# A change to a kernel

A Trainium2 kernel in raw Bass. Each change is traced through the code before it is run; then its result is given, and at the end why.

## The inputs

From the reference program:

~~~python
kernel_name = 'mk_adaln_d1_jaxref_r4_392f64'
~~~

The reference program's inputs, by name, type and shape:

~~~text
L0_attn_x: float32 [8, 512, 256]
L0_attn_gamma_h: float32 [256]
L0_attn_wq_h: float32 [256, 512]
L0_attn_wkv_h: float32 [256, 1024]
L0_attn_wo_h: float32 [512, 256]
L0_attn_ln_g: float32 [256]
L0_attn_ln_b: float32 [256]
L0_attn_wqkv_l: float32 [256, 1536]
L0_attn_wo_l: float32 [512, 256]
L0_attn_rt_q: float32 [256]
L0_attn_rt_kv: float32 [256]
L0_ffn_W_fc: float32 [1024, 256]
L0_ffn_W_proj: float32 [256, 1024]
L0_c: float32 [8, 256]
L0_wmod: float32 [256, 1536]
~~~

## The kernel

This version passes the check below. Parts that the changes do not touch are left out, as marked.

~~~python
from contextlib import ExitStack
import numpy as np
import concourse.bass as bass
from concourse import mybir
F32 = mybir.dt.float32
F32R = mybir.dt.float32r
BF16 = mybir.dt.bfloat16
I32 = mybir.dt.int32
ALU = mybir.AluOpType
ACT = mybir.ActivationFunctionType
AX = mybir.AxisListType
P = 128
B, N, D = 8, 512, 256
H, DH = 8, 64
INNER = H * DH
W = 64
SEL = 256
F = 4 * D
STEPS = 5
T = N // P
KD = D // P
PAIRS = H // 2
NW = N // W
FT = F // P
WF_HIGH = 3 * KD
LOW_PARTS = 3 * KD + 1
LIGHT = PAIRS * T
HEAVY = PAIRS * (SEL // P)
SLOTS = LIGHT + HEAVY
# ... lines 30 to 80 stand in the diff
}
BANKED = {s: [u for u in units if u[0] != "YA"] for s, units in SEGMENTS.items()}
# ... lines 83 to 103 left out
    bank, before = i % BANKS, i // BANKS
# ... lines 105 to 113 left out
        half, f = divmod(i, FT)
        return f, slice(half * N // 2, (half + 1) * N // 2)
    return i, slice(0, N)
def norm_tokens(segment, i):
    half, k = divmod(i, KD)
    tiles = half_tiles(half if segment == "tail" else None)
    return k, tiles, slice(tiles.start * P, tiles.stop * P)
def half_tiles(half):
    return range(T) if half is None else range(half * T // 2, (half + 1) * T // 2)
def score_columns(s, part):
# ... lines 124 to 126 left out
    return (W if m == 0 and part == 0 else 0), (2 * W if m == T - 1 and part == 1 else 3 * W)
def probs_columns(s, part):
    lo, hi = score_columns(s, part)
    first = part * SEL if s >= LIGHT else (1 - part) * 3 * W
    return slice(first + lo, first + hi)
def probs_buffer(s):
    return s % T if s < LIGHT else (1, 2, T)[(s - LIGHT) % 3]
def adaln_block_kernel(nc, x, gamma_h, wq_h, wkv_h, wo_h, ln_g, ln_b, wqkv_l, wo_l, rt_q, rt_kv,
                       w_fc, w_proj, c, wmod, out):
    with ExitStack() as ctx:
        def sb(name, shape, dt=F32):
            return ctx.enter_context(nc.sbuf_tensor(name, shape, dt))
        def sem(name):
            return ctx.enter_context(nc.semaphore(name))
# ... lines 141 to 143 left out
        ident = sb("ident", [P, P])
# ... lines 145 to 159 left out
        xa = sb("xa", [P, T, D])
        h1 = sb("h1", [P, T, D])
        hn = sb("hn", [P, T, D])
        bn6 = sb("bn6", [P, 3, T, 6])
        mv = sb("mv", [P, 3, T, 2])
        veps = sb("veps", [P, 4, T])
        rstd = sb("rstd", [P, 4, T])
# ... lines 167 to 170 left out
        xT = [sb(f"xT{i}", [P, KD, N], F32R) for i in range(2)]
# ... lines 172 to 182 left out
        probs = sb("probs", [P, T + 1, 2 * SEL])
        probsT = sb("probsT", [P, 512])
        row_min = sb("row_min", [P, 3, 2])
        row_sum = sb("row_sum", [P, 3, 2])
        row_inv = sb("row_inv", [P, 3, 2])
# ... lines 188 to 195 left out
        gate_a = sb("gate_a", [P, D])
        gate_b = sb("gate_b", [P, D])
# ... lines 198 to 205 stand in the diff
        lg = hid[:, 0, :].rearrange("p (a d) -> p a d", a=2)
# ... lines 207 to 221 left out
        ps_scores = ctx.enter_context(nc.psum_tensor("ps_scores", [P, 2, 512], F32))
# ... lines 223 to 232 left out
        x_loaded = sem("x_loaded")
# ... lines 234 to 252 left out
        inv_ready = sem("inv_ready")
        probs_ready = sem("probs_ready")
        pT_ready = sem("pT_ready")
        pT_copied = sem("pT_copied")
        oT_ready = sem("oT_ready")
        oT_copied = sem("oT_copied")
        ln_chain = sem("ln_chain")
# ... lines 260 to 272 left out
        xT_high = sem("xT_high")
# ... lines 274 to 280 left out
        lx_loaded = sem("lx_loaded")
        gate_a_loaded = sem("gate_a_loaded")
        gate_b_loaded = sem("gate_b_loaded")
        lx_ready = sem("lx_ready")
# ... lines 285 to 287 left out
        x2_ready = sem("x2_ready")
        d_chain = sem("d_chain")
        z3_ready = sem("z3_ready")
        h2_high = sem("h2_high")
# ... lines 292 to 301 left out
        final_ready = sem("final_ready")
        waits_passed = sem("waits_passed")
        out_stored = sem("out_stored")
        def wait_drained(eng, segment, b, *units):
            last = {}
            for u in sorted(units, key=BANKED[segment].index):
                bank, before = bank_use(segment, b, u)
                last[bank] = before + 1
            for bank, count in last.items():
                eng.wait_ge(drained[bank], count)
        def mlp_weight(part, unit):
# ... lines 313 to 315 left out
            return wprojT[part][:, 2 * i:2 * i + 2, :].rearrange("p a n -> p (a n)")
        def low_made_of(segment, b, i):
# ... lines 318 to 323 stand in the diff
            squared, square = (hid_squared, hid_square[:, cols]) if low is hid_low else \
# ... lines 325 to 327 left out
            wait_drained(eng, segment, b, ("FC", i))
# ... lines 329 to 338 left out
        def final(eng, n, half):
            sp2 = spikes[:, half, :].rearrange("p (t d) -> p t d", t=2)
            eng.wait_ge(gate_b_loaded, 16 * n + 16)
            eng.wait_ge(y_free, 2 * n + half + 3)
# ... lines 343 to 349 stand in the diff
        @block.sync
        def _(sp):
# ... lines 352 to 388 left out
            def load_sorted(segment, n):
                sp.wait_ge(scattered, 128 * n + 128)
                seal_waits(sp)
                if segment != "start":
                    wait_drained(sp, segment, n - 1, ("HT", 1))
# ... lines 394 to 396 left out
            def store(n, half):
# ... lines 398 to 406 stand in the diff
            def iteration(segment, b, first=False, last=False):
                if not last:
                    sp.wait_ge(xT_high, 2 * b + 2)
                    sp.dma_start(xa[:, :, :], batch(x, b + 1)).then_inc(x_loaded, 16)
# ... lines 411 to 413 left out
                if not first:
# ... lines 415 to 420 stand in the diff
                else:
                    wait_drained(sp, segment, b, ("WP", 3))
# ... lines 423 to 428 stand in the diff
            load_sorted("start", 0)
            iteration("first", 0, first=True)
            for b in range(1, B - 1):
                iteration("loop", b)
# ... lines 433 to 439 stand in the diff
        @block.gpsimd
        def _(pool):
            pool.memset(ident[:, :], 0.0).then_inc(consts_made, 1)
# ... lines 443 to 459 left out
            def rstd1(n):
                pool.wait_ge(mv1_ready, n + 1)
                seal_waits(pool)
                rstd_of(0, pool_chain, 5 * n + 1).then_inc(rstd1_ready, 1)
# ... lines 464 to 484 left out
            def scatter(segment, n, r, t):
                if t == 0:
                    wait_drained(pool, segment, n - 1, ("RK", r))
                    pool.wait_ge(hn_ready, n + 1)
                    if not (isinstance(n, int) and n == 0):
                        pool.wait_ge(sorted_loaded, 32 * n)
                    seal_waits(pool)
                pool.indirect_dma_start(out=sorted_rows[r], out_offset=bass.IndirectOffsetOnAxis(
                    ap=rank[:, r, t:t + 1], axis=0), in_=hn[:, t, :], in_offset=None).then_inc(scattered, 16)
# ... lines 494 to 499 left out
            def gather(n, last, in_tail=False):
                pool.wait_ge(rank_saved, n + 1)
# ... lines 502 to 507 stand in the diff
                    pool.indirect_dma_start(out=gathered[:, t, :], out_offset=None, in_=routed_out,
                                            in_offset=bass.IndirectOffsetOnAxis(ap=rank_kept[:, t:t + 1], axis=0)
                                            ).then_inc(there, 16)
            def rstd3(n, half=None):
                count = n + 1 + (half or 0)
                pool.wait_ge(mv3_ready, count)
                seal_waits(pool)
                rstd_of(2, pool_chain3, count, half_tiles(half)).then_inc(rstd3_ready, 1)
            def low_part(segment, b, k):
                wait_drained(pool, segment, b, ("ZT", k))
# ... lines 518 to 527 stand in the diff
                    if segment != "tail" or i % 2 == 0:
# ... lines 529 to 560 stand in the diff
            rstd2(0)
            norm_rows("start", 0)
            pool.wait_ge(low_made, KD)
            pool.memset(probs[:, 0, :], 0.0).then_inc(zeros_made, 1)
# ... lines 565 to 569 left out
            iteration("first", 0, first=True)
# ... lines 571 to 581 stand in the diff
            act.dma_start(ln_cols[:, 0, :], ln_g.rearrange("(k p) -> p k", p=P), allow_slow_non_contiguous=True).then_inc(small_loaded, 16)
# ... lines 583 to 585 left out
            act.activation(silu[:, 1, :], silu[:, 0, :], ACT.Exp, scale=-1.0).then_inc(exp_c, 1)
# ... lines 587 to 663 left out
            def exp_step(n, s):
                act.wait_ge(min_ready, n + 1)
                if isinstance(n, int) and n == 0:
                    act.wait_ge(zero_rows_stored, 16)
                    act.wait_ge(zeros_made, 2)
                for part in range(2):
# ... lines 670 to 683 stand in the diff
                if not (isinstance(n, int) and n == 0):
                    act.wait_ge(oT_ready, n)
                if s < LIGHT:
                    act.activation(probsT[:, 0:6 * W].rearrange("p (i c n) -> p c i n", i=3, c=2),
                                   ps_pT[:, :, 0:3 * W].rearrange("p c (i n) -> p c i n", i=3),
                                   ACT.Copy).then_inc(pT_copied, 1)
                else:
                    act.activation(probsT[:, :].rearrange("p (c n) -> p c n", c=2), ps_pT,
                                   ACT.Copy).then_inc(pT_copied, 1)
            def iteration(segment, b, first=False, last=False):
                for s in range(SLOTS):
                    n = SLOTS * b + s
# ... lines 696 to 708 stand in the diff
            exp_step(1, 1)
            normalize(0, 0)
            iteration("first", 0, first=True)
# ... lines 712 to 718 stand in the diff
        def _(pe):
# ... lines 720 to 731 left out
            def unit(segment, b, u):
# ... lines 733 to 758 left out
                elif kind in ("HQ", "HK"):
                    r = 0 if kind == "HQ" else 1
                    if i == 0:
                        pe.wait_ge(hT_high, 2 * b + 1 + r)
                        if bank_use(segment, b, u)[0] != bank_use(segment, b, ("HT", r))[0]:
                            wait_drained(pe, segment, b, ("HT", r))
                    w = wq_r if kind == "HQ" else wkv_r
                    for j in range(2):
                        c0 = (2 * i + j) * P
                        ins = split_product(ps[:, j * SEL:(j + 1) * SEL], lambda p, k, cc: w[p][:, k, cc],
                                            slice(c0, c0 + P), lambda p, k, cc: hT[p][:, r, k, cc], slice(0, SEL))
# ... lines 770 to 782 stand in the diff
                elif kind == "ZT":
# ... lines 784 to 786 left out
                elif kind == "Z3":
                    k, tiles, _ = norm_tokens(segment, i)
# ... lines 789 to 813 left out
                elif kind == "FC":
                    if i == 0:
                        pe.wait_ge(h2_high, 2 * b)
                        pe.wait_ge(h2_low, 2 * b)
                    if i == FT:
                        pe.wait_ge(h2_high, 2 * b + KD)
# ... lines 820 to 826 stand in the diff
                f, tokens = chunk_tokens(segment, i)
# ... lines 828 to 838 left out
            def scores(segment, b, n, s):
# ... lines 840 to 842 left out
                if s < LIGHT:
# ... lines 844 to 849 stand in the diff
                        w = h ^ c
                        lo, hi = score_columns(s, w)
# ... lines 852 to 865 left out
            def turn(n, s):
                pe.wait_ge(probs_ready, n + 1)
                if not (isinstance(n, int) and n == 0):
                    pe.wait_ge(pT_copied, n)
                for i in range(3 if s < LIGHT else 4):
                    for c in range(2):
                        run = (i - 1) % 3 if s < LIGHT else i ^ 2 * c
                        rows = slice(c * W, (c + 1) * W)
                        ins = pe.transpose(ps_pT[:, c, i * W:(i + 1) * W],
                                           probs[rows, probs_buffer(s), run * P:(run + 1) * P], ident[rows, rows])
                ins.then_inc(pT_ready, 1)
            def attend(segment, b, n, s):
                pe.wait_ge(pT_copied, n + 1)
                if n > 0:
                    pe.wait_ge(oT_copied, n)
                pe.wait_ge(exp_ready, min(n + 4, SLOTS * B))
                halves = [slice(i * W, (i + 1) * W) for i in range(2)]
                if s < LIGHT:
# ... lines 884 to 887 left out
                    cols = [slice(p * P + h * DH, p * P + (h + 1) * DH) for h in range(2)]
# ... lines 889 to 898 left out
                else:
# ... lines 900 to 903 left out
                    cols = [slice(p * P + h * DH, p * P + (h + 1) * DH) for h in range(2)]
# ... lines 905 to 909 left out
            def iteration(segment, b, first=False, last=False):
# ... lines 911 to 922 stand in the diff
            pe.wait_ge(silu_ready, 1)
# ... lines 924 to 953 left out
            wait_drained(pe, "start", -1, *PROJECTED_AHEAD)
            iteration("first", 0, first=True)
# ... lines 956 to 990 stand in the diff
                for t in range(T):
                    ins = dve.scalar_tensor_tensor(out=h1[:, t, :], in0=xa[:, t, :], scalar=rstd[:, 0, t:t + 1],
                                                   in1=mod_a[:, 1, :], op0=ALU.mult, op1=ALU.add)
                ins.then_inc(h1_ready, 1)
            def stats2(n):
                dve.wait_ge(h1_ready, n + 1)
                for t in range(T):
                    ins = dve.bn_stats(bn6[:, 1, t, :], h1[:, t, :])
                ins.then_inc(ln_chain, 1)
                dve.wait_ge(ln_chain, 3 * n + 3)
                seal_waits(dve)
                for t in range(T):
                    ins = dve.bn_aggr(mv[:, 1, t, :], bn6[:, 1, t, :])
                ins.then_inc(mv2_ready, 1)
            def router_scores(n, r):
                if isinstance(n, int) and n == 0 and r == 0:
                    dve.wait_ge(small_loaded, 80)
                if r == 1:
                    dve.wait_ge(score_ready, 2 * n + 1)
                for t in range(T):
                    ins = dve.tensor_tensor_reduce(products[:, t, :], h1[:, t, :], router[:, r, :], 1.0, 0.0,
                                                   ALU.mult, ALU.add, score[:, r, t:t + 1])
                ins.then_inc(score_ready, 1)
            def second_norm(n):
                dve.wait_ge(mv2_ready, n + 1)
                dve.wait_ge(rstd2_ready, n + 1)
                for t in range(T):
                    ins = dve.tensor_scalar(xa[:, t, :], h1[:, t, :], mv[:, 1, t, 0:1], rstd[:, 1, t:t + 1],
                                            ALU.subtract, ALU.mult)
                ins.then_inc(z_ready, 1)
            def compare(segment, n, r, tiles=range(T)):
# ... lines 1022 to 1033 left out
                                                   in1=later[:, :], op0=ALU.is_equal, op1=ALU.mult)
                if tiles.stop == T:
# ... lines 1036 to 1042 stand in the diff
                if kind == "Z3":
                    dve.wait_ge(highs, KD * n + i + 1)
# ... lines 1045 to 1065 stand in the diff
                for t in half_tiles(half):
                    ins = dve.bn_aggr(mv[:, 2, t, :], bn6[:, 2, t, :])
                ins.then_inc(mv3_ready, 1)
            def third_norm(n, half=None):
                count = n + 1 + (half or 0)
# ... lines 1071 to 1077 stand in the diff
                n = b - 1
# ... lines 1079 to 1081 left out
                if step == 1:
                    dve.wait_ge(hid_used, FT * n + chunks)
# ... lines 1084 to 1086 left out
                dve.wait_ge(lif_chain, done + step - 1)
                dve.scalar_tensor_tensor(out=spk, in0=yh, scalar=THRESHOLDS[step - 1], in1=spk, op0=ALU.is_gt,
                                         op1=ALU.add).then_inc(y_free if step == STEPS else lif_chain, 1)
            def minimum(n, s):
# ... lines 1091 to 1106 stand in the diff
                dst, (p, m) = (loT, divmod(s, T)) if s < LIGHT else (hoT, divmod(s - LIGHT, SEL // P))
                dve.tensor_reduce(dst[:, p, m * P:(m + 1) * P], ps_oT.rearrange("p g n -> p n g"), AX.X,
                                  ALU.add).then_inc(oT_copied, 1)
            def unit(segment, b, u):
                kind, i = u
                if kind in ("WF", "WP"):
                    ps, free = drain(segment, b, u)
# ... lines 1114 to 1116 left out
                elif kind in ("V", "NV", "HV"):
                    if segment == "start":
                        dve.wait_ge(mod_stored, 32)
                    ps, free = drain(segment, b, u)
                    dve.tensor_copy(v_r[:, i, :] if kind == "HV" else v[:, i, :], ps[:, :]).then_inc(free, 1)
                elif kind == "HT":
                    ps, free = drain(segment, b, u)
# ... lines 1124 to 1128 left out
                    ins.then_inc(free, 1)
                elif kind == "RK":
                    ps, free = drain(segment, b, u)
# ... lines 1132 to 1145 stand in the diff
            def routed_weights(k):
                dve.wait_ge(high_made, KD + 1 + 2 * k)
                dve.tensor_tensor(wq_r[1][:, k, :], raw_wq[:, k, :], wq_r[0][:, k, :].bitcast(F32),
                                  ALU.subtract).then_inc(low_made, 1)
# ... lines 1150 to 1196 stand in the diff
            step = [0]
            def link(ins):
                step[0] += 1
                ins.then_inc(setup_chain, 1)
                dve.wait_ge(setup_chain, step[0])
# ... lines 1202 to 1207 left out
            ps, free = drain("setup", 0, ("SC", 0))
# ... lines 1209 to 1258 left out
            iteration("first", 0, first=True)
# ... lines 1260 to 1279 stand in the diff
                square_low(dve, "tail", B, FT + 2 * s - 1)
# ... lines 1281 to 1284 left out
            dve.wait_ge(final_ready, 2 * B)
# ... lines 1286 to 1303 left out
~~~

## The check

Each version is built for the chip and then run in the instruction-level simulator with its race detector on. The run must end, and the outputs must be finite and agree with the reference within bounds. A version can fail by a data race, a semaphore race, a deadlock, NaN or inf, wrong values, a read of memory that it has not written, or a refusal by the build. The simulator fills memory that was never written with NaN and refuses most reads of bytes that still belong to an earlier tile. The race detector takes semaphore waits and drains, with what follows from them, as order. Queue order serves between TensorE's matmuls and transposes, except in the row-tile case below; on another engine it does not order a compute instruction's write after an earlier compute instruction's read, whatever the distance. It also counts as data races, when nothing orders them, two engines on one PSUM bank and 32-partition quadrant, reads included; two matmuls from different row tiles of one tiling mode into one bank and quadrant; and two Pool instructions in which different Q7 cores both read or both write the same 16 partitions, the cores being counted from each operand's start partition. A wait on an engine's compute instruction covers its earlier compute instructions. Most reads of SBUF or PSUM bytes last written under another tensor's name are refused, padding included.

## Change 1, to the kernel above

~~~diff
--- before.py
+++ after.py
@@ -30,51 +30,78 @@
 SCALE = DH ** -0.5
 BANKS = 2
 SLOT_UNITS = {
-    0: [("HT", 0), ("V", 3)],
-    1: [("HO", 0), ("HO", 1)],
-    2: [("HT", 1), ("Q", 2)],
-    3: [("HV", 1)],
-    4: [("K", 2)],
+    0: [("HT", 0), ("K", 1), ("HT", 1)],
+    1: [("V", 3), ("HO", 0)],
+    2: [("HO", 1)],
+    3: [("Q", 2)],
+    4: [("K", 2), ("LO", 3)],
     5: [("Q", 3)],
     6: [("K", 3)],
-    7: [("HV", 0), ("Z3", 0), ("Z3", 1)],
-    8: [("FC", 0), ("FC", 1)],
-    9: [("HQ", 0), ("FC", 2), ("YA", 0)],
-    10: [("FC", 3), ("YA", 1), ("SR", 0)],
-    11: [("FC", 4), ("YA", 2)],
-    12: [("FC", 5), ("YA", 3), ("HK", 0)],
-    13: [("RK", 0), ("FC", 6), ("YA", 4), ("SR", 1)],
-    14: [("FC", 7), ("YA", 5)],
-    15: [("YA", 6), ("ZT", 0)],
-    16: [("YA", 7), ("ZT", 1), ("RK", 1)],
-    17: [("HQ", 1), ("HK", 1)],
-    18: [("LO", 0), ("NQ", 0)],
-    19: [("LO", 1), ("NK", 0)],
-    20: [("LO", 2), ("NV", 0)],
-    21: [("LO", 3), ("NQ", 1)],
-    22: [("NV", 1), ("NK", 1)],
-    23: [("NV", 2)],
+    7: [("HV", 1)],
+    8: [("HV", 0)],
+    9: [("Z3", 0), ("Z3", 1), ("HQ", 0)],
+    10: [("HK", 0), ("FC", 0)],
+    11: [("FC", 1), ("SR", 0)],
+    12: [("FC", 2), ("YA", 0)],
+    13: [("FC", 3), ("YA", 1)],
+    14: [("FC", 4), ("YA", 2), ("RK", 0), ("SR", 1)],
+    15: [("FC", 5), ("YA", 3)],
+    16: [("HQ", 1), ("FC", 6), ("YA", 4)],
+    17: [("HK", 1), ("FC", 7), ("YA", 5)],
+    18: [("YA", 6), ("ZT", 0), ("ZT", 1), ("RK", 1)],
+    19: [("YA", 7), ("NQ", 0)],
+    20: [("NK", 0), ("NV", 0)],
+    21: [("LO", 0), ("NV", 1)],
+    22: [("LO", 1), ("NQ", 1)],
+    23: [("LO", 2), ("NV", 2)],
 }
-FIRST_UNITS = {8: [("WF", 0), ("WF", 1)], 9: [("WF", 2)], 10: [("WF", 3), ("WP", 0)], 11: [("WP", 1)],
-               12: [("WP", 2)], 13: [("WP", 3)]}
+LAST_ORDER = [*range(LIGHT // 2), *range(LIGHT, SLOTS)] + [p * T + m for m in range(T) for p in (2, 3)]
+LAST_UNITS = {
+    0: [("HT", 0), ("K", 1), ("HT", 1)],
+    1: [("V", 3), ("HO", 0), ("HO", 1)],
+    2: [("HQ", 0)],
+    3: [("HK", 0), ("LO", 3)],
+    4: [("HV", 1)],
+    5: [("HQ", 1)],
+    6: [("HK", 1)],
+    7: [("HV", 0)],
+    8: [("Z3", 0), ("Z3", 1)],
+    9: [("FC", 0), ("Q", 2)],
+    10: [("FC", 1), ("K", 2)],
+    11: [("FC", 2), ("YA", 0)],
+    12: [("FC", 3), ("YA", 1)],
+    13: [("Q", 3), ("FC", 4), ("YA", 2)],
+    14: [("K", 3)],
+    15: [("FC", 5), ("YA", 3)],
+    16: [("FC", 6), ("YA", 4)],
+    17: [("FC", 7), ("YA", 5)],
+    18: [("HX", 0), ("HX", 1)],
+    19: [("YA", 6), ("YA", 7)],
+    20: [("LX", 0)],
+    22: [("LX", 1)],
+}
+FIRST_UNITS = {8: [("WF", 0)], 9: [("WF", 1)], 10: [("WF", 2)], 11: [("WF", 3), ("WP", 0)], 12: [("WP", 1)],
+               13: [("WP", 2), ("WP", 3)]}
 FIRST_WEIGHTS = [u for units in FIRST_UNITS.values() for u in units]
-MLP_UNITS = ("HO", "Z3", "FC", "YA")
-NEXT_UNITS = ("ZT", "SR", "RK", "NQ", "NK", "NV")
-PROJECTED_AHEAD = [("NQ", 1), ("NK", 1), ("NV", 0), ("NV", 1), ("NV", 2)]
+EARLIER_UNITS = [(k, i) for k in ("HO", "Z3", "FC", "YA") for i in range(FT)] + [("LO", T - 1)]
+PROJECTED_AHEAD = [("NQ", 1), ("NV", 0), ("NV", 1), ("NV", 2)]
 def slot_units(slot, first, last):
-    units = [u for u in SLOT_UNITS[slot]
-             if not (first and u[0] in MLP_UNITS) and not (last and u[0] in NEXT_UNITS)]
+    if last:
+        return LAST_UNITS.get(slot, [])
+    units = [u for u in SLOT_UNITS[slot] if not (first and u in EARLIER_UNITS)]
     return units + FIRST_UNITS.get(slot, []) if first else units
+def slot_at(position, last):
+    return LAST_ORDER[position] if last and 0 <= position < SLOTS else position % SLOTS
 def iteration_units(first, last):
     return [u for s in range(SLOTS) for u in slot_units(s, first, last)]
 SEGMENTS = {
     "setup": [("SC", 0), ("MB", 0), ("MC", 0)] + [("MR", i) for i in range(3)],
     "start": [("ZT", 0), ("ZT", 1), ("SR", 0), ("NQ", 0), ("NK", 0), ("RK", 0), ("NV", 0), ("SR", 1), ("NV", 1),
-              ("NQ", 1), ("NV", 2), ("RK", 1), ("NK", 1)],
+              ("NQ", 1), ("NV", 2), ("RK", 1)],
     "first": iteration_units(True, False),
     "loop": iteration_units(False, False),
     "last": iteration_units(False, True),
-    "tail": [("HO", 0), ("HO", 1), ("Z3", 0), ("Z3", 1), ("FC", 0), ("FC", 1), ("FC", 2), ("YA", 0),
+    "tail": [("LX", 2), ("LX", 3), ("Z3", 0), ("Z3", 1), ("FC", 0), ("FC", 1), ("FC", 2), ("YA", 0),
              ("Z3", 2), ("Z3", 3)]
             + [u for i in range(3, 2 * FT) for u in (("FC", i), ("YA", i - 2))]
             + [("YA", 2 * FT - 2), ("YA", 2 * FT - 1)],
@@ -198,8 +225,10 @@
         lx = sb("lx", [P, T, D])
         gathered = hn
         x2 = sb("x2", [P, T, D])
-        h2T = xT
+        x2_last = h1
+        lg_last = xa
         hT = [sb(f"hT{i}", [P, 2, KD, SEL], F32R) for i in range(2)]
+        hT_whole = [t[:, :, :, :].rearrange("p r k n -> p (r k n)").rearrange("p (k n) -> p k n", k=KD) for t in hT]
         hid = sb("hid", [P, 3, N])
         hid_parts = [sb(f"hid_parts{i}", [P, 2, N], F32R) for i in range(2)]
         hid_relu = hid[:, 0:2, :]
@@ -318,6 +347,14 @@
             if segment != "tail":
                 return hid_low, FT * (b - 1) + i + 1
             return (tail_low, i // 2 + 1) if i % 2 else (hid_low, FT * (B - 1) + i // 2 + 1)
+        def h2T(segment):
+            return hT_whole if segment == "last" else xT
+        def light_batch(segment, b, u):
+            if u[0] == "LX":
+                return B - 1
+            return b - 1 if u == ("LO", T - 1) else b
+        def x2_rows(n):
+            return x2_last if n == B - 1 else x2
         def square_low(eng, segment, b, i):
             _, cols = chunk_tokens(segment, i)
             low, count = low_made_of(segment, b, i)
@@ -343,7 +380,7 @@
             eng.tensor_tensor(sp2, sp2, gate_b[:, :].unsqueeze(1).to_broadcast([P, 2, D]),
                               ALU.mult).then_inc(out_chain, 1)
             eng.wait_ge(out_chain, 2 * n + half + 1)
-            eng.tensor_tensor(sp2, sp2, x2[:, 2 * half:2 * half + 2, :], ALU.add).then_inc(final_ready, 1)
+            eng.tensor_tensor(sp2, sp2, x2_rows(n)[:, 2 * half:2 * half + 2, :], ALU.add).then_inc(final_ready, 1)
         def seal_waits(eng):
             eng.sem_inc(waits_passed, 1)
         block = ctx.enter_context(nc.Block())
@@ -398,9 +435,9 @@
                 sp.wait_ge(final_ready, 2 * n + half + 2)
                 sp.dma_start(batch(out, n)[:, 2 * half:2 * half + 2, :],
                              spikes[:, half, :].rearrange("p (t d) -> p t d", t=2)).then_inc(out_stored, 16)
-            def store_ho(segment, b):
+            def store_ho(segment, b, kind="HO"):
                 for t in range(2):
-                    wait_drained(sp, segment, b, ("HO", t))
+                    wait_drained(sp, segment, b, (kind, t))
                     seal_waits(sp)
                 sp.dma_start(routed_out[N - SEL:N, :].rearrange("(t p) d -> p t d", p=P),
                              ho).then_inc(ho_stored, 16)
@@ -415,6 +452,7 @@
                     sp.wait_ge(final_ready, 2 * b - 1)
                     sp.dma_start(gate_b[:, :], mod_row(b - 1, 3, 4)).then_inc(gate_b_loaded, 16)
                     store_ho(segment, b)
+                    wait_drained(sp, segment, b, ("LO", 3))
                 sp.dma_start(gate_a[:, :], mod_row(b, 2, 3)).then_inc(gate_a_loaded, 16)
                 if not first:
                     sp.wait_ge(x2_ready, b)
@@ -423,6 +461,8 @@
                 sp.dma_start(lx[:, :, :], batch(x, b)).then_inc(lx_loaded, 16)
                 if not last:
                     load_sorted(segment, b + 1)
+                if last:
+                    store_ho(segment, b, "HX")
                 if not first:
                     store(b - 1, 0)
                     store(b - 1, 1)
@@ -433,7 +473,6 @@
             iteration("last", B - 1, last=True)
             sp.wait_ge(final_ready, 2 * B - 1)
             sp.dma_start(gate_b[:, :], mod_row(B - 1, 3, 4)).then_inc(gate_b_loaded, 16)
-            store_ho("tail", B)
             store(B - 1, 0)
             store(B - 1, 1)
             sp.wait_ge(out_stored, 32 * B + 16)
@@ -502,6 +541,8 @@
                 pool.wait_ge(ho_stored, 16 * n + 16)
                 if not last:
                     pool.wait_ge(scattered, 128 * n + 256)
+                if in_tail:
+                    wait_drained(pool, "last", n, ("Z3", 0), ("Z3", 1))
                 seal_waits(pool)
                 for t in range(T):
                     there = tail_gathered if in_tail and t >= T // 2 else rows_gathered
@@ -518,10 +559,13 @@
                 pool.wait_ge(xT_high, 2 * b + k + 3)
                 pool.tensor_tensor(xT[1][:, k, :], full[:, k, :], xT[0][:, k, :].bitcast(F32),
                                    ALU.subtract).then_inc(xT_low, 1)
-            def add_x(segment, b, t):
-                pool.wait_ge(lx_loaded, 16 * b + 16)
-                wait_drained(pool, segment, b, ("LO", t))
-                pool.tensor_tensor(lx[:, t, :], lx[:, t, :], lg[:, t % 2, :], ALU.add).then_inc(lx_ready, 1)
+            def add_x(segment, b, u):
+                kind, t = u
+                n = light_batch(segment, b, u)
+                rows = lg_last[:, t, :] if kind == "LX" else lg[:, t % 2, :]
+                pool.wait_ge(lx_loaded, 16 * n + 16)
+                wait_drained(pool, segment, b, u)
+                pool.tensor_tensor(lx[:, t, :], lx[:, t, :], rows, ALU.add).then_inc(lx_ready, 1)
             def unit(segment, b, u):
                 kind, i = u
                 if kind == "FC":
@@ -529,32 +573,34 @@
                         square_low(pool, segment, b, i)
                 elif kind == "ZT":
                     low_part(segment, b, i)
-                elif kind == "LO":
-                    add_x(segment, b, i)
+                elif kind in ("LO", "LX"):
+                    add_x(segment, b, u)
             def iteration(segment, b, first=False, last=False):
                 for s in range(SLOTS):
                     for u in slot_units(s, first, last):
                         unit(segment, b, u)
+                    if not last and s == 3:
+                        rstd1(b + 1)
                     if not first:
                         if s == 3:
                             gather(b - 1, last)
-                        if s == 5:
+                        if s == (6 if last else 7):
                             rstd3(b - 1)
-                        if s == 20:
+                        if last and s == 19:
+                            gather(b, True, in_tail=True)
+                        if s == 23:
                             final(pool, b - 1, 0)
                     if s == 3:
                         save_rank(b)
                     if not last:
-                        if s == 2:
-                            rstd1(b + 1)
-                        if s == 7:
+                        if s == 10:
                             rstd2(b + 1)
-                        if s == 8:
+                        if s == 11:
                             norm_rows(segment, b + 1)
-                        if 14 <= s < 14 + T:
-                            scatter(segment, b + 1, 0, s - 14)
-                        if 17 <= s < 17 + T:
-                            scatter(segment, b + 1, 1, s - 17)
+                        if 15 <= s < 15 + T:
+                            scatter(segment, b + 1, 0, s - 15)
+                        if 18 <= s < 18 + T:
+                            scatter(segment, b + 1, 1, s - 18)
                 if not first:
                     final(pool, b - 1, 1)
             rstd1(0)
@@ -571,11 +617,13 @@
             for b in range(1, B - 1):
                 iteration("loop", b)
             iteration("last", B - 1, last=True)
-            gather(B - 1, True, in_tail=True)
-            for half in range(2):
-                rstd3(B - 1, half)
+            rstd3(B - 1, 0)
+            add_x("tail", B, ("LX", 2))
+            add_x("tail", B, ("LX", 3))
+            rstd3(B - 1, 1)
             for u in SEGMENTS["tail"]:
-                unit("tail", B, u)
+                if u[0] != "LX":
+                    unit("tail", B, u)
             final(pool, B - 1, 0)
         @block.scalar
         def _(act):
@@ -670,14 +718,14 @@
                     lo, hi = score_columns(s, part)
                     ins = act.activation(probs[:, probs_buffer(s), probs_columns(s, part)],
                                          ps_scores[:, part, lo:hi], ACT.Exp,
-                                         bias=row_min[:, s % 3, part:part + 1], scale=-1.0,
-                                         accum_out=row_sum[:, s % 3, part:part + 1])
+                                         bias=row_min[:, n % 3, part:part + 1], scale=-1.0,
+                                         accum_out=row_sum[:, n % 3, part:part + 1])
                 ins.then_inc(exp_ready, 1)
             def normalize(n, s):
                 act.wait_ge(inv_ready, n + 1)
                 for part in range(2):
                     rows = probs[:, probs_buffer(s), probs_columns(s, part)]
-                    ins = act.activation(rows, rows, ACT.Identity, scale=row_inv[:, s % 3, part:part + 1])
+                    ins = act.activation(rows, rows, ACT.Identity, scale=row_inv[:, n % 3, part:part + 1])
                 ins.then_inc(probs_ready, 1)
             def copy_pT(n, s):
                 act.wait_ge(pT_ready, n + 1)
@@ -696,13 +744,13 @@
                     if first and s in (1, 2):
                         routed_weights(s - 1)
                     if not (first and s == 0):
-                        copy_pT(n - 1, (s - 1) % SLOTS)
+                        copy_pT(n - 1, slot_at(s - 1, last))
                     if not (last and s + 2 >= SLOTS):
-                        exp_step(n + 2, (s + 2) % SLOTS)
+                        exp_step(n + 2, slot_at(s + 2, last))
                     for u in slot_units(s, first, last):
                         unit(segment, b, u)
                     if not (last and s + 1 >= SLOTS):
-                        normalize(n + 1, (s + 1) % SLOTS)
+                        normalize(n + 1, slot_at(s + 1, last))
             for u in SEGMENTS["start"]:
                 unit("start", -1, u)
             exp_step(0, 0)
@@ -712,7 +760,7 @@
             for b in range(1, B - 1):
                 iteration("loop", b)
             iteration("last", B - 1, last=True)
-            copy_pT(SLOTS * B - 1, SLOTS - 1)
+            copy_pT(SLOTS * B - 1, LIGHT - 1)
             for u in SEGMENTS["tail"]:
                 unit("tail", B, u)
         @block.tensor
@@ -770,13 +818,14 @@
                 elif kind == "HV":
                     ins = split_product(ps[:, :], lambda p, k, cc: hT[p][:, 1, k, cc], slice(i * P, i * P + P),
                                         lambda p, k, cc: wkv_r[p][:, k, cc], slice(INNER, 2 * INNER))
-                elif kind == "LO":
-                    pe.wait_ge(oT_copied, SLOTS * b + LIGHT)
+                elif kind in ("LO", "LX"):
+                    slots = SLOTS * light_batch(segment, b, u)
+                    pe.wait_ge(oT_copied, slots + (LAST_ORDER.index(LIGHT - T + i) + 1 if kind == "LX" else LIGHT))
                     for p in range(PAIRS):
                         ins = pe.matmul(ps[:, 0:D], loT[:, p, i * P:(i + 1) * P], wo_light[:, p, :],
                                         start=(p == 0), stop=(p == PAIRS - 1))
-                elif kind == "HO":
-                    pe.wait_ge(oT_copied, SLOTS * b)
+                elif kind in ("HO", "HX"):
+                    pe.wait_ge(oT_copied, SLOTS * b if kind == "HO" else SLOTS * b + LAST_ORDER.index(SLOTS - 1) + 1)
                     for p in range(PAIRS):
                         ins = pe.matmul(ps[:, 0:D], hoT[:, p, i * P:(i + 1) * P], wo_heavy[:, p, :],
                                         start=(p == 0), stop=(p == PAIRS - 1))
@@ -820,7 +869,7 @@
                         pe.wait_ge(h2_low, 2 * b + KD)
                     f, cols = chunk_tokens(segment, i)
                     ins = split_product(ps[:, cols], lambda p, k, cc: wfcT[p][:, k, cc], slice(f * P, f * P + P),
-                                        lambda p, k, cc: h2T[p][:, k, cc], cols)
+                                        lambda p, k, cc: h2T(segment)[p][:, k, cc], cols)
                 ins.then_inc(full_bank, 1)
             def project(segment, b, i):
                 n = FT * (b - 1) + i
@@ -844,6 +893,8 @@
                     p, m = divmod(s, T)
                     if s == 0:
                         wait_drained(pe, segment, b, ("NQ", 0), ("NK", 0))
+                    if m == 0 and p == 1:
+                        wait_drained(pe, segment, b, ("K", 1))
                     if m == 0 and p > 1:
                         wait_drained(pe, segment, b, ("Q", p), ("K", p))
                     for h, c in ((0, 0), (1, 1), (1, 0), (0, 1)):
@@ -911,12 +962,12 @@
                 for s in range(SLOTS):
                     n = SLOTS * b + s
                     if not (last and s + 2 >= SLOTS):
-                        scores(segment, b, n + 2, (s + 2) % SLOTS)
+                        scores(segment, b, n + 2, slot_at(s + 2, last))
                     for u in slot_units(s, first, last):
                         unit(segment, b, u)
-                    turn(n, s)
+                    turn(n, slot_at(s, last))
                     if not (first and s == 0):
-                        attend(segment, b, n - 1, (s - 1) % SLOTS)
+                        attend(segment, b, n - 1, slot_at(s - 1, last))
                 if not last:
                     wait_drained(pe, segment, b, *PROJECTED_AHEAD)
             pe.wait_ge(consts_made, 6)
@@ -956,35 +1007,41 @@
             for b in range(1, B - 1):
                 iteration("loop", b)
             iteration("last", B - 1, last=True)
-            attend("tail", B, SLOTS * B - 1, SLOTS - 1)
+            unit("tail", B, ("LX", 2))
+            attend("tail", B, SLOTS * B - 1, LIGHT - 1)
             for u in SEGMENTS["tail"]:
-                unit("tail", B, u)
+                if u != ("LX", 2):
+                    unit("tail", B, u)
         @block.vector
         def _(dve):
             def drain(segment, b, unit):
                 bank, before = bank_use(segment, b, unit)
                 dve.wait_ge(filled[bank], before + 1)
                 return ps_unit[bank], drained[bank]
-            def stats1(n):
-                dve.wait_ge(x_loaded, 16 * n + 16)
-                for t in range(T):
+            def stats1(n, tiles=range(T)):
+                if tiles.start == 0:
+                    dve.wait_ge(x_loaded, 16 * n + 16)
+                for t in tiles:
                     ins = dve.bn_stats(bn6[:, 0, t, :], xa[:, t, :])
+                if tiles.stop < T:
+                    return
                 ins.then_inc(ln_chain, 1)
                 dve.wait_ge(ln_chain, 3 * n + 1)
                 seal_waits(dve)
                 for t in range(T):
                     ins = dve.bn_aggr(mv[:, 0, t, :], bn6[:, 0, t, :])
                 ins.then_inc(mv1_ready, 1)
-            def center(n):
-                if isinstance(n, int) and n == 0:
+            def center(n, tiles=range(T)):
+                if n == 0:
                     wait_drained(dve, "setup", 0, ("MB", 0))
-                else:
+                elif tiles.start == 0:
                     dve.wait_ge(mod_a_loaded, 16 * n)
                 dve.wait_ge(mv1_ready, n + 1)
-                for t in range(T):
+                for t in tiles:
                     ins = dve.scalar_tensor_tensor(out=xa[:, t, :], in0=xa[:, t, :], scalar=mv[:, 0, t, 0:1],
                                                    in1=mod_a[:, 0, :], op0=ALU.subtract, op1=ALU.mult)
-                ins.then_inc(ln_chain, 1)
+                if tiles.stop == T:
+                    ins.then_inc(ln_chain, 1)
             def modulate(n):
                 dve.wait_ge(ln_chain, 3 * n + 2)
                 dve.wait_ge(rstd1_ready, n + 1)
@@ -1036,7 +1093,7 @@
                     ins.then_inc(compared, 1)
             def high_part(segment, b, unit):
                 kind, i = unit
-                n, highs, parts = (b + 1, xT_high, xT) if kind == "ZT" else (b - 1, h2_high, h2T)
+                n, highs, parts = (b + 1, xT_high, xT) if kind == "ZT" else (b - 1, h2_high, h2T(segment))
                 k, _, cols = norm_tokens(segment, i)
                 wait_drained(dve, segment, b, unit)
                 dve.tensor_copy(parts[0][:, k, cols], full[:, k, cols]).then_inc(highs, 1)
@@ -1045,21 +1102,26 @@
                     dve.tensor_tensor(parts[1][:, k, cols], full[:, k, cols], parts[0][:, k, cols].bitcast(F32),
                                       ALU.subtract).then_inc(h2_low, 1)
             def add_rows(n, half=None):
-                dve.wait_ge(lx_ready, T * n + T)
+                dve.wait_ge(lx_ready, T * n + half_tiles(half).stop)
                 if half is None:
                     dve.wait_ge(rows_gathered, 64 * n + 64)
                 elif half == 0:
                     dve.wait_ge(rows_gathered, 64 * n + 32)
                 else:
                     dve.wait_ge(tail_gathered, 32)
-                dve.wait_ge(final_ready, 2 * n + 1)
+                if half is None:
+                    dve.wait_ge(final_ready, 2 * n + 1)
                 ts = slice(half_tiles(half).start, half_tiles(half).stop)
-                dve.tensor_tensor(x2[:, ts, :], lx[:, ts, :], gathered[:, ts, :], ALU.add).then_inc(x2_ready, 1)
-            def stats3(n, half=None):
+                dve.tensor_tensor(x2_rows(n)[:, ts, :], lx[:, ts, :], gathered[:, ts, :], ALU.add).then_inc(x2_ready, 1)
+            def stats3(n, half=None, tiles=None):
                 count = n + 1 + (half or 0)
-                dve.wait_ge(x2_ready, count)
-                for t in half_tiles(half):
-                    ins = dve.bn_stats(bn6[:, 2, t, :], x2[:, t, :])
+                tiles = tiles or half_tiles(half)
+                if tiles.start == half_tiles(half).start:
+                    dve.wait_ge(x2_ready, count)
+                for t in tiles:
+                    ins = dve.bn_stats(bn6[:, 2, t, :], x2_rows(n)[:, t, :])
+                if tiles.stop < half_tiles(half).stop:
+                    return
                 ins.then_inc(d_chain, 1)
                 dve.wait_ge(d_chain, count)
                 seal_waits(dve)
@@ -1071,7 +1133,7 @@
                 dve.wait_ge(mv3_ready, count)
                 dve.wait_ge(rstd3_ready, count)
                 for t in half_tiles(half):
-                    ins = dve.tensor_scalar(gathered[:, t, :], x2[:, t, :], mv[:, 2, t, 0:1], rstd[:, 2, t:t + 1],
+                    ins = dve.tensor_scalar(gathered[:, t, :], x2_rows(n)[:, t, :], mv[:, 2, t, 0:1], rstd[:, 2, t:t + 1],
                                             ALU.subtract, ALU.mult)
                 ins.then_inc(z3_ready, 1)
             def neuron(b, half, step, chunks=FT):
@@ -1091,16 +1153,16 @@
                 dve.wait_ge(scores_ready, n + 1)
                 (lo, hi), other = score_columns(s, 0), score_columns(s, 1)
                 if (lo, hi) == other:
-                    ins = dve.tensor_reduce(row_min[:, s % 3, :], ps_scores[:, :, lo:hi], AX.X, ALU.min)
+                    ins = dve.tensor_reduce(row_min[:, n % 3, :], ps_scores[:, :, lo:hi], AX.X, ALU.min)
                 else:
-                    dve.tensor_reduce(row_min[:, s % 3, 0:1], ps_scores[:, 0, lo:hi], AX.X, ALU.min)
+                    dve.tensor_reduce(row_min[:, n % 3, 0:1], ps_scores[:, 0, lo:hi], AX.X, ALU.min)
                     lo, hi = other
-                    ins = dve.tensor_reduce(row_min[:, s % 3, 1:2], ps_scores[:, 1, lo:hi], AX.X,
+                    ins = dve.tensor_reduce(row_min[:, n % 3, 1:2], ps_scores[:, 1, lo:hi], AX.X,
                                             ALU.min)
                 ins.then_inc(min_ready, 1)
             def invert(n, s):
                 dve.wait_ge(exp_ready, n + 1)
-                dve.reciprocal(row_inv[:, s % 3, :], row_sum[:, s % 3, :]).then_inc(inv_ready, 1)
+                dve.reciprocal(row_inv[:, n % 3, :], row_sum[:, n % 3, :]).then_inc(inv_ready, 1)
             def copy_out(n, s):
                 dve.wait_ge(oT_ready, n + 1)
                 dve.wait_ge(scores_ready, min(n + 5, SLOTS * B))
@@ -1132,14 +1194,18 @@
                     if segment != "start":
                         dve.wait_ge(rank_saved, b + 1)
                     dve.tensor_copy(rank[:, i, :], ps[:, 0:T]).then_inc(free, 1)
-                elif kind == "LO":
+                elif kind in ("LO", "LX"):
                     ps, free = drain(segment, b, u)
-                    dve.wait_ge(gate_a_loaded, 16 * b + 16)
-                    if i >= 2:
-                        dve.wait_ge(lx_ready, T * b + i - 1)
-                    dve.tensor_tensor(lg[:, i % 2, :], ps[:, 0:D], gate_a[:, :], ALU.mult).then_inc(free, 1)
-                elif kind == "HO":
+                    n = light_batch(segment, b, u)
+                    dve.wait_ge(gate_a_loaded, 16 * n + 16)
+                    if kind == "LO" and i >= 2:
+                        dve.wait_ge(lx_ready, T * n + i - 1)
+                    rows = lg_last[:, i, :] if kind == "LX" else lg[:, i % 2, :]
+                    dve.tensor_tensor(rows, ps[:, 0:D], gate_a[:, :], ALU.mult).then_inc(free, 1)
+                elif kind in ("HO", "HX"):
                     ps, free = drain(segment, b, u)
+                    if kind == "HX":
+                        dve.wait_ge(gate_a_loaded, 16 * b + 16)
                     dve.tensor_tensor(ho[:, i, :], ps[:, 0:D], gate_a[:, :], ALU.mult).then_inc(free, 1)
                 elif kind in ("ZT", "Z3"):
                     high_part(segment, b, u)
@@ -1150,47 +1216,60 @@
                 dve.wait_ge(high_made, KD + 2 + 2 * k)
                 dve.tensor_tensor(wkv_r[1][:, k, :], raw_wkv[k], wkv_r[0][:, k, :].bitcast(F32),
                                   ALU.subtract).then_inc(low_made, 1)
-            NEURON = {17: [(0, 1), (0, 2)], 18: [(0, 3), (0, 4), (0, 5)], 19: [(1, 1), (1, 2)],
-                      20: [(1, 3), (1, 4), (1, 5)]}
+            NEURON = {20: [(0, 1), (0, 2)], 21: [(0, 3), (0, 4)], 22: [(0, 5), (1, 1), (1, 2)],
+                      23: [(1, 3), (1, 4), (1, 5)]}
+            LAST_NEURON = {20: [(0, 1), (0, 2), (0, 3)], 21: [(0, 4), (0, 5), (1, 1)], 22: [(1, 2), (1, 3)],
+                           23: [(1, 4), (1, 5)]}
             def stages(segment, b, s, first, last):
-                if not first:
-                    if s == 5:
+                if last:
+                    if s == 6:
                         add_rows(b - 1)
                         stats3(b - 1)
+                    if s == 7:
+                        third_norm(b - 1)
+                    for half, step in LAST_NEURON.get(s, []):
+                        neuron(b, half, step)
+                    return
+                if not first:
                     if s == 6:
+                        add_rows(b - 1)
+                        stats3(b - 1, tiles=range(1))
+                    if s == 7:
+                        stats3(b - 1, tiles=range(1, T))
+                    if s == 8:
                         third_norm(b - 1)
                     for half, step in NEURON.get(s, []):
                         neuron(b, half, step)
-                if not last:
-                    if s == 1:
-                        stats1(b + 1)
-                    if s == 3:
-                        center(b + 1)
-                    if s == 4:
-                        modulate(b + 1)
-                    if s == 8:
-                        router_scores(b + 1, 0)
-                    if s == 9:
-                        router_scores(b + 1, 1)
-                    if s == 10:
-                        second_norm(b + 1)
-                    if s in (11, 12):
-                        compare(segment, b + 1, 0, range(2 * (s - 11), 2 * (s - 10)))
-                    if s in (14, 15):
-                        compare(segment, b + 1, 1, range(2 * (s - 14), 2 * (s - 13)))
+                if s == 1:
+                    stats1(b + 1, range(2))
+                if s == 2:
+                    stats1(b + 1, range(2, T))
+                if s in (3, 4):
+                    center(b + 1, range(2 * (s - 3), 2 * (s - 2)))
+                if s == 5:
+                    modulate(b + 1)
+                if s == 10:
+                    stats2(b + 1)
+                    router_scores(b + 1, 0)
+                if s == 11:
+                    router_scores(b + 1, 1)
+                if s in (12, 13):
+                    compare(segment, b + 1, 0, range(2 * (s - 12), 2 * (s - 11)))
+                if s == 14:
+                    second_norm(b + 1)
+                if s in (15, 16):
+                    compare(segment, b + 1, 1, range(2 * (s - 15), 2 * (s - 14)))
             def iteration(segment, b, first=False, last=False):
                 for s in range(SLOTS):
                     n = SLOTS * b + s
                     if first and s in (2, 3):
                         routed_weights(s - 2)
                     if not (first and s < 2):
-                        copy_out(n - 2, (s - 2) % SLOTS)
+                        copy_out(n - 2, slot_at(s - 2, last))
                     if not (last and s + 1 >= SLOTS):
-                        invert(n + 1, (s + 1) % SLOTS)
+                        invert(n + 1, slot_at(s + 1, last))
                     if not (last and s + 2 >= SLOTS):
-                        minimum(n + 2, (s + 2) % SLOTS)
-                    if not last and s == 7:
-                        stats2(b + 1)
+                        minimum(n + 2, slot_at(s + 2, last))
                     for u in slot_units(s, first, last):
                         unit(segment, b, u)
                     stages(segment, b, s, first, last)
@@ -1260,20 +1339,21 @@
             for b in range(1, B - 1):
                 iteration("loop", b)
             iteration("last", B - 1, last=True)
-            copy_out(SLOTS * B - 2, SLOTS - 2)
-            copy_out(SLOTS * B - 1, SLOTS - 1)
-            for t in range(2):
-                unit("tail", B, ("HO", t))
-            for half in range(2):
-                add_rows(B - 1, half)
-                stats3(B - 1, half)
-            for half in range(2):
-                third_norm(B - 1, half)
+            add_rows(B - 1, 0)
+            stats3(B - 1, 0)
+            copy_out(SLOTS * B - 2, slot_at(SLOTS - 2, True))
+            unit("tail", B, ("LX", 2))
+            third_norm(B - 1, 0)
+            copy_out(SLOTS * B - 1, slot_at(SLOTS - 1, True))
+            unit("tail", B, ("LX", 3))
+            add_rows(B - 1, 1)
+            stats3(B - 1, 1)
             for i in range(KD):
                 high_part("tail", B, ("Z3", i))
             for i in range(1, FT, 2):
                 square_low(dve, "tail", B, i)
                 if i == 1:
+                    third_norm(B - 1, 1)
                     for j in range(KD, 2 * KD):
                         high_part("tail", B, ("Z3", j))
             for s in range(1, STEPS):
~~~

### Trace

1. Hunks in order.
- Tables: `SLOT_UNITS` respread; `K 1` moves into slot 0; `LO 3` moves to slot 4 of the next iteration; new `LAST_ORDER`, `LAST_UNITS`, `slot_at`; `PROJECTED_AHEAD` drops `NK 1`; tail gets `LX 2`, `LX 3`.
- Buffers: `x2_last = h1`, `lg_last = xa`, `hT_whole` is a view of `hT`; `h2T(segment)`, `light_batch`, `x2_rows` are added.
- `final` reads `x2_rows(n)`.
- Sync: `store_ho` takes a kind; `gate_a` reload waits for `LO 3`; an `HX` store is added in last.
- Pool: `gather` for the last batch moves to slot 19 of last; `add_x` takes `LX`; the rstd, norm and scatter slots shift.
- Scalar: `row_min`, `row_sum`, `row_inv` are indexed by `n % 3`; `slot_at` picks the slot.
- Tensor: `LX`, `HX` waits on `oT_copied`; `K 1` wait in `scores`; `slot_at`.
- Vector: `stats1`, `center`, `stats3` are split; `add_rows`, `stages` and the tail are rearranged.

2. Constants: T = 4, PAIRS = 4, LIGHT = 16, HEAVY = 4·2 = 8, SLOTS = 24. `LAST_ORDER` is positions 0–7: slots 0–7; positions 8–15: slots 16–23; positions 16–23: slots 8, 12, 9, 13, 10, 14, 11, 15. All 24 slots appear once. `LIGHT - 1` = 15 is the last slot, matching `copy_pT(SLOTS * B - 1, LIGHT - 1)` and the final `attend`.

3. Are Q and K of pairs 1 to 3 ready in the new order? `scores` for position s+2 precedes the units of slot s. Pair 1 starts at position 4, issued at 2; `K 1` is in slot 0. In last, slot 8 is at position 16, issued at 14; `Q 2`, `K 2` are in slots 9 and 10. Slot 12 is at position 17, issued at 15; `Q 3`, `K 3` are in 13 and 14. The PE therefore waits only on units it already issued, so no cycle arises here.

4. Is the `n % 3` change of the statistics sound? In normal iterations 24 is divisible by 3, so `n % 3 == s % 3`. In last, positions 16 and 17 hold slots 8 and 12; `n % 3` gives 168+16 = 184 → 1 and 185 → 2. The two rows are separate. That closes the three statistics tensors.

5. `probs` is not indexed by n. `probs_buffer(s)` is `s % T if s < LIGHT else (1, 2, T)[(s - LIGHT) % 3]`. In the normal order: slots 13, 14, 15 use 1, 2, 3; slots 16, 17, 18 use 1, 2, 4; slots 22, 23 use 1, 2; next slots 0, 1, 2 use 0, 1, 2. The smallest reuse distance is 3.
In last: positions 7, 8, 9 are slots 7, 16, 17, buffers 3, 1, 2; buffer 1 was used at position 5, distance 3. Position 15 is slot 23, buffer 2. Position 16 is slot 8, buffer 0. Position 17 is slot 12, and 12 % 4 = 0, buffer 0 again. The distance is 1. The same holds for 9/13 (buffer 1), 10/14 (2), 11/15 (3).

6. Could the two slots use different columns of the buffer? `probs_columns` gives `first = (1 - part) * 3 * W` for every light slot, plus `score_columns(s, part)`. The printed return depends on m and part; m = 0 for both 8 and 12, giving (W, 3W) for part 0 and (0, 3W) for part 1. The bytes are identical.

7. Order on the Scalar engine. At position 14 it issues `exp_step` for position 16 (slot 8), n = 184. At position 15 it issues `copy_pT` of position 14, then `exp_step` of position 17 (slot 12), n = 185, then the units, then `normalize(184, 8)`. So slot 12's exponentials overwrite slot 8's in `probs[:, 0, ...]` before slot 8 has been scaled or transposed. `exp_step` waits only `min_ready >= 186`, besides the n = 0 waits; nothing holds it back for buffer 0.

8. Is this merely deterministic damage, or also unordered? `normalize(184, 8)` waits `inv_ready >= 185`; `invert(184)` waits `exp_ready >= 185`, which covers exp 184 only. Exp 185 raises `exp_ready` to 186. So normalise reads and writes bytes that exp 185 has just written, and its `inv_ready >= 185` does not cover exp 185. The check does not take queue order there as order.

9. Across engines it is plainer. At position 16 the PE runs `turn(184, 8)`, reading `probs[rows, 0, ...]` after `probs_ready >= 185`. Meanwhile Scalar at position 16 issues `copy_pT(183, 23)`, which waits `pT_ready >= 184`, i.e. turn 183; then exp 186; then `normalize(185, 12)`, writing buffer 0. Its wait `inv_ready >= 186` comes from `invert(185)`, which needs `exp_ready >= 186`. Does exp 186 bring an order? It needs `min_ready >= 187`, from `scores` 186, which the PE issues before `turn(184)`. So none of these covers turn 184. `pT_ready >= 185` is first awaited by Scalar at position 17. The read and the write are unordered. The Trainium skill's overview says engines run in parallel and synchronise only through semaphores, which matches.

10. Does a hang come earlier in last? `HX` store: `ho_stored` counts HO for b = 1..7 plus HX = 8·16 = 128, and `gather(7)` needs 16·7+16 = 128. `lx_ready`: three LO in first, four in each later iteration, and `LO 3` in last, makes 28; LX 0 and LX 1 make 30, which `add_rows(7, 0)` needs (28+2). `LX 0` is in slot 20 and needs `oT_copied` for slot 12 (`LIGHT - T + 0`), position 17, so 168+18; DVE copies it at position 19. `HX` at slot 18 needs slot 23, position 15, copied at position 17. All are reachable.

11. Does `LO 3` one iteration late read overwritten `loT`? It reads columns of m = 3, rewritten first by slot 3, whose copy is at position 5 behind `oT_ready` of an `attend` the PE issues at slot 4 after the unit. `LO 3` is at slot 4 (3 in last). Closed. `gate_a` reload has the new `wait_drained(sp, segment, b, ("LO", 3))`. Closed.

12. Weighing. Steps 7–9 stand on every schedule: adjacent light slots of one m share one probabilities buffer in the last iteration only. The values would also be wrong for the last batch, but they are compared after the run, while the detector sees exp/normalise and normalise/transpose with no ordering wait. No deadlock was found before that point, and the data stays finite. The forecast is a data race on `probs`.

Verdict before the run: it fails with a data race (chance of passing: 4 in 100).

### Result

The version failed with a data race.

~~~text
RaceCondition: Single-core race (core 0)
WRITE(probs) without proper synchronization with prior op READ(probs) which is PE instruction #6133, but this WRITE is only synchronized with PE instructions through #6132.
Prior Instruction I-12101 :  PE Matmult wait:S[pT_copied]>=184 out=[dt.float32@ps_turned_set:[[1024, 128], [1, 64]]] in=[dt.float32@ident_set:[[128, 64], [1, 64]], dt.float32@probs_set+256:[[2560, 64], [1, 128]]] start_tensor_calc=True stop_tensor_calc=True is_transpose=True tile_size=(64, 128) tile_position=(0, 0) 
Current Instruction I-3954 : ACT Activation wait:S[inv_ready]>=186 out=[dt.float32@probs_set+256:[[2560, 128], [1, 128]]] in=[dt.float32@probs_set+256:[[2560, 128], [1, 128]], 0, dt.float32@row_inv_set+4:[[6, 128], [1, 1]], 0] func=ActivationFunctionType.Identity 
~~~

## Trying a fix

Steps 5 to 9 found it. PE instruction #6133 is in the `turn` of slot 8, reading buffer 0 under `pT_copied` >= 184; the ACT write is `normalize` of slot 12 under `inv_ready` >= 186. `LAST_ORDER` must keep one buffer's uses three positions apart, and `LX` must follow it.

~~~diff
--- before.py
+++ after.py
@@ -56,5 +56,6 @@
     23: [("LO", 2), ("NV", 2)],
 }
-LAST_ORDER = [*range(LIGHT // 2), *range(LIGHT, SLOTS)] + [p * T + m for m in range(T) for p in (2, 3)]
+LAST_ORDER = [*range(LIGHT // 2), *range(LIGHT, SLOTS)] + [p * T + m for p, m in (
+    (2, 0), (2, 1), (2, 2), (3, 0), (2, 3), (3, 1), (3, 2), (3, 3))]
 LAST_UNITS = {
     0: [("HT", 0), ("K", 1), ("HT", 1)],
@@ -78,6 +79,6 @@
     18: [("HX", 0), ("HX", 1)],
     19: [("YA", 6), ("YA", 7)],
-    20: [("LX", 0)],
-    22: [("LX", 1)],
+    21: [("LX", 0)],
+    23: [("LX", 1)],
 }
 FIRST_UNITS = {8: [("WF", 0)], 9: [("WF", 1)], 10: [("WF", 2)], 11: [("WF", 3), ("WP", 0)], 12: [("WP", 1)],
~~~

The order ends 8, 9, 10, 12, 11, 13, 14, 15, so reuse is at least three positions apart, entry from the heavy slots included, and `copy_pT` has awaited the older turn before the overwrite. Slots 12 and 13 finish at positions 19 and 21, copied at 21 and 23, where `LX 0` and `LX 1` now stand; unit order and counts stay. `LX 2` still follows its attend. A second fault late in the tail, hidden so far, is the main risk. Chance of passing: 80 in 100.

The patched version passed the check.

The run confirms the new `LAST_ORDER` with `LX 0` and `LX 1` moved to slots 21 and 23; neither edit ran alone, and the version was not run on a chip. It cures the reuse at distance one, keeps the buffer choice, and gives up the strict m-outer order and one slot of earliness for each of those units. The try's "`LAST_ORDER` must keep" is too strong: a buffer choice that keeps the distance and the light edge columns would serve too. No late tail fault showed.

## Why change 1 failed

The deciding rule, from the code, is that with the waits as written a buffer may return only after three positions: `exp_step(n + 3)` follows `copy_pT(n)`, which waits for turn n. The old order kept distance 3 or more, which protected the passing kernel.

A chip would be harmed (not run). Slot 12's exponentials overwrite slot 8's before these are normalized, and the skill's overview says that engines synchronize only through semaphores.

The trace in hindsight. Steps 5 to 7 found the shared buffer and step 9 the reported pair, with the right counts.

Step 8 passes over FC 5, which Scalar issues between exp 185 and normalize 184. There Scalar waits with `wait_drained` for FC 5's own Relu, and a wait on an engine's compute instruction covers its earlier compute instructions, so exp 185 is ordered before normalize 184. The message names the transpose read against a later write.

Step 12 repeats this oversight with "the detector sees exp/normalise". Only normalize against transpose is reported. Its "the data stays finite" is a guess that no run shows.

The result settles the doubt about turn 184. The patched version keeps the buffer choice and spaces its uses apart.

To carry over. When a change reorders slots whose buffer is chosen by slot number, list the buffer for each position in the new order and compare the smallest reuse distance with the distance that the consumer's waits cover.
